# A change to a kernel

A Trainium2 kernel in Tile. Each change is traced through the code before it is run; then its result is given, and at the end why.

## The reference

~~~python
import numpy as np
import jax
import jax.numpy as jnp
def _softmax(x, axis=-1):
    return jax.nn.softmax(x, axis=axis)
def _gelu(x):
    return jax.nn.gelu(x, approximate=True)
def _silu(x):
    return jax.nn.silu(x)
def _sigmoid(x):
    return jax.nn.sigmoid(x)
def _layernorm(x, axis=-1, eps=1e-05):
    m = jnp.mean(x, axis=axis, keepdims=True)
    v = jnp.var(x, axis=axis, keepdims=True)
    return (x - m) / jnp.sqrt(v + eps)
def _scatter_add(tgt, idx, src, axis=0):
    return tgt.at[idx].add(src)
def _segment_sum(src, seg, n):
    return jax.ops.segment_sum(src, seg, n)
kernel_name = 'mk_gnn_preln_d2_gnn_r8_89a80f'
def setup_inputs(seed: int=0):
    np.random.seed(seed)
    _w = jnp.asarray
    def _rec_inputs():
        import jax
        import jax.numpy as jnp
        _gk = jax.random.key(seed)
        x = -0.0005121 + 1.001 * jax.random.normal(jax.random.fold_in(_gk, 1), (6250, 64), jnp.float32)
        _s = jax.random.randint(jax.random.fold_in(_gk, 2), (100000,), 0, 6250, jnp.int32)
        _d = jax.random.randint(jax.random.fold_in(_gk, 3), (100000,), 0, 6250, jnp.int32)
        _loop = jnp.arange(6250, dtype=jnp.int32)
        src = jnp.concatenate([_s, _d, _loop])
        dst = jnp.concatenate([_d, _s, _loop])
        _o = jnp.argsort(dst, stable=True)
        src = src[_o]
        dst = dst[_o]
        edge_attr_64 = 0.000189758 + 1.00013 * jax.random.normal(jax.random.fold_in(_gk, 11), (206250, 64), jnp.float32)
        edge_weight = jax.random.uniform(jax.random.fold_in(_gk, 13), (206250,), jnp.float32, 0.0, 0.999998)
        return (x, src, dst, edge_attr_64, edge_weight)
    x, src, dst, edge_attr_64, edge_weight = _rec_inputs()
    def _L0_gnn_setup():
        import jax, jax.numpy as jnp
        import numpy as np
        N, E = (6250, 100000)
        NODE_D, EDGE_D, HID = (64, 64, 64)
        key = jax.random.key(seed)
        ks = jax.random.split(key, 12)
        node_features = jax.random.normal(ks[0], (N, NODE_D), dtype=jnp.float32)
        edge_index = jax.random.randint(ks[1], (2, E), 0, N, dtype=jnp.int64)
        edge_features = jax.random.normal(ks[2], (E, EDGE_D), dtype=jnp.float32)
        s = 0.05
        W1 = jax.random.normal(ks[3], (NODE_D + EDGE_D, HID), dtype=jnp.float32) * s
        b1 = jax.random.normal(ks[4], (HID,), dtype=jnp.float32) * s
        W2 = jax.random.normal(ks[5], (HID, HID), dtype=jnp.float32) * s
        b2 = jax.random.normal(ks[6], (HID,), dtype=jnp.float32) * s
        U1 = jax.random.normal(ks[7], (NODE_D + HID, HID), dtype=jnp.float32) * s
        c1 = jax.random.normal(ks[8], (HID,), dtype=jnp.float32) * s
        U2 = jax.random.normal(ks[9], (HID, NODE_D), dtype=jnp.float32) * s
        c2 = jax.random.normal(ks[10], (NODE_D,), dtype=jnp.float32) * s
        return {'node_features': node_features, 'edge_index': edge_index, 'edge_features': edge_features, 'W1': W1, 'b1': b1, 'W2': W2, 'b2': b2, 'U1': U1, 'c1': c1, 'U2': U2, 'c2': c2}
    _L0_gnn_all = _L0_gnn_setup()
    _L0_gnn_in = {k: v for k, v in _L0_gnn_all.items() if k in ('W1', 'b1', 'W2', 'b2', 'U1', 'c1', 'U2', 'c2')}
    del _L0_gnn_all
    def _L1_gnn_setup():
        import jax, jax.numpy as jnp
        import numpy as np
        N_NODES = 6250
        N_EDGES = 100000
        D_FEAT = 64
        key = jax.random.key(seed)
        k1, k2, k3 = jax.random.split(key, 3)
        x = jax.random.normal(k1, (N_NODES, D_FEAT), dtype=jnp.float32)
        eidx = jax.random.randint(k2, (2, N_EDGES), 0, N_NODES, dtype=jnp.int64)
        enorm = jax.random.uniform(k3, (N_EDGES,), dtype=jnp.float32)
        return {'x': x, 'eidx': eidx, 'enorm': enorm}
    _L1_gnn_all = _L1_gnn_setup()
    _L1_gnn_in = {k: v for k, v in _L1_gnn_all.items() if k in ()}
    del _L1_gnn_all
    return {'x': x, 'src': src, 'dst': dst, 'edge_attr_64': edge_attr_64, 'edge_weight': edge_weight, 'L0_gnn_W1': _L0_gnn_in['W1'], 'L0_gnn_b1': _L0_gnn_in['b1'], 'L0_gnn_W2': _L0_gnn_in['W2'], 'L0_gnn_b2': _L0_gnn_in['b2'], 'L0_gnn_U1': _L0_gnn_in['U1'], 'L0_gnn_c1': _L0_gnn_in['c1'], 'L0_gnn_U2': _L0_gnn_in['U2'], 'L0_gnn_c2': _L0_gnn_in['c2']}
def reference(x, src, dst, edge_attr_64, edge_weight, L0_gnn_W1, L0_gnn_b1, L0_gnn_W2, L0_gnn_b2, L0_gnn_U1, L0_gnn_c1, L0_gnn_U2, L0_gnn_c2):
    import jax
    import jax.numpy as jnp
    def _L0_gnn_ref(node_features, edge_index, edge_features, W1, b1, W2, b2, U1, c1, U2, c2):
        import jax, jax.numpy as jnp
        import numpy as np
        N, E = (6250, 100000)
        NODE_D, EDGE_D, HID = (64, 64, 64)
        src = edge_index[0]
        dst = edge_index[1]
        src_features = node_features[src]
        msg_input = jnp.concatenate([src_features, edge_features], axis=-1)
        h = jax.nn.relu(msg_input @ W1 + b1)
        messages = h @ W2 + b2
        aggregated = jax.ops.segment_sum(messages, dst, num_segments=node_features.shape[0])
        update_input = jnp.concatenate([node_features, aggregated], axis=-1)
        g = jax.nn.relu(update_input @ U1 + c1)
        new_node_features = g @ U2 + c2
        return new_node_features
    def _L1_gnn_ref(x, eidx, enorm):
        import jax, jax.numpy as jnp
        import numpy as np
        N_NODES = 6250
        N_EDGES = 100000
        D_FEAT = 64
        sidx, tidx = (eidx[0], eidx[1])
        message = x[sidx] * enorm[:, None]
        res = jax.ops.segment_sum(message, tidx, num_segments=x.shape[0])
        return res
    edge_index = jnp.stack([src, dst])
    h = jnp.maximum(_layernorm(x, axis=-1), 0.0)
    x = x + _L0_gnn_ref(h, edge_index, edge_attr_64, L0_gnn_W1, L0_gnn_b1, L0_gnn_W2, L0_gnn_b2, L0_gnn_U1, L0_gnn_c1, L0_gnn_U2, L0_gnn_c2)
    h = jnp.maximum(_layernorm(x, axis=-1), 0.0)
    x = x + _L1_gnn_ref(h, edge_index, edge_weight)
    return x
_drawn_inputs = setup_inputs
def setup_inputs(seed=0):
    import zlib
    import numpy as np
    out = dict(_drawn_inputs(seed))
    spreads = {}
    factors = {'edge_attr_64': 3.034, 'L0_gnn_c1': 4.032, 'L0_gnn_b1': 2.75}
    for name, (base, spread) in spreads.items():
        noise = np.random.default_rng([zlib.crc32(name.encode()), seed]).standard_normal(out[name].shape)
        drawn = base * np.exp(spread * noise) if base else spread * noise
        out[name] = jnp.asarray(drawn.astype(out[name].dtype))
    for name, factor in factors.items():
        out[name] = (out[name] * factor).astype(out[name].dtype)
    return out
~~~

## The kernel

This version passes the check below. Parts that the changes do not touch are left out, as marked.

~~~python
from contextlib import ExitStack
import numpy as np
import concourse.bass as bass
from concourse import mybir
from concourse.masks import make_identity
from concourse._compat import with_exitstack
F32 = mybir.dt.float32
BF16 = mybir.dt.bfloat16
F16 = mybir.dt.float16
I16 = mybir.dt.int16
I32 = mybir.dt.int32
AF = mybir.ActivationFunctionType
ALU = mybir.AluOpType
AX = mybir.AxisListType
PSUM = bass.MemoryType.PSUM
DRAM = bass.MemoryType.DRAM
P = 128
D = 64
W = 64
CT = 16
HC = CT // 2
SC = 4 * CT
# ... lines 23 to 32 stand in the diff
CF = 2
TR = 11
GBUF = 5
FILL = 2
SLICE = 5
HP = 800
GB = (4, 4, 8, 8, 8, 8)
EQ = 231
A_END = 0.84
SINGLE = 3
QC = 4 * BC
UC = 64
# ... lines 45 to 47 left out
class Dims:
    def __init__(self, n, e):
        self.n, self.e = n, e
        self.nb = -(-n // P)
        self.np_ = self.nb * P
        self.t = -(-e // P)
        self.nch = -(-(self.t + 2) // CT)
# ... lines 55 to 110 left out
def gnn(ctx: ExitStack, tc, dm: Dims, a, out):
    nc = tc.nc
    NB, NPD, TP, NCH, NCK, NPR = dm.nb, dm.np_, dm.tp, dm.nch, dm.nchunk, dm.npair
    BANKS = dm.banks
    NPB = -(-NPR // P)
    NU = NPD // UC
    UPC = BC // UC
    cp = ctx.enter_context(tc.tile_pool(name="cp", bufs=1))
    dr = ctx.enter_context(tc.tile_pool(name="dr", bufs=1, space=DRAM))
    st = ctx.enter_context(tc.tile_pool(name="st", bufs=2))
    ident = cp.tile([P, P], F32, name="ident")
    make_identity(nc, ident)
    iot_i = cp.tile([P, P], I32, name="iot_i")
    nc.gpsimd.iota(iot_i, pattern=[[1, P]], base=0, channel_multiplier=0)
    pb98_i = cp.tile([P, NPB], I32, name="pb98_i")
    nc.gpsimd.iota(pb98_i, pattern=[[2 * NB * P, NPB]], base=0, channel_multiplier=2 * NB)
    cmp_i = cp.tile([P, NB], I32, name="cmp_i")
    nc.gpsimd.iota(cmp_i, pattern=[[P, NB]], base=0, channel_multiplier=1)
    iot = cp.tile([P, P], F32, name="iot")
    ident16 = cp.tile([P, P], F16, name="ident16")
    iot4 = cp.tile([P, P, 4], F16, name="iot4")
    iev4 = cp.tile([P, W // 2, 4], F16, name="iev4")
    ones = cp.tile([P, 1], F32, name="ones")
    nc.gpsimd.memset(ones, 1.0)
    ones16 = cp.tile([P, 1], F16, name="ones16")
    nc.gpsimd.memset(ones16, 1.0)
    pb98 = cp.tile([P, NPB], F32, name="pb98")
# ... lines 138 to 143 stand in the diff
    wb = cp.tile([D + 1, D], F32, name="wb")
# ... lines 145 to 158 stand in the diff
    etab = dr.tile([dm.ep, 3], F32, name="etab")
    JS = NB - SINGLE
    adr = [dr.tile([dm.cols(k) // UC, P, JS, UC], F32, name=f"adr{k}") for k in range(NCK)]
    asd = [dr.tile([P, SINGLE, min(QC, NPD - q)], F32, name=f"asd{q}") for q in range(0, NPD, QC)]
    def gather(to, table, idx):
        nc.gpsimd.indirect_dma_start(
            out=to, out_offset=None, in_=table, in_offset=bass.IndirectOffsetOnAxis(ap=idx, axis=0)
        )
    gp = ctx.enter_context(tc.tile_pool(name="gp", bufs=GBUF))
    ip = ctx.enter_context(tc.tile_pool(name="ip", bufs=2))
    srcs = {}
    def load_src(k):
        if k < dm.nsc:
            srcs[k] = ip.tile([P, SC], I32, tag="src", name="src")
            nc.scalar.dma_start(srcs[k], a["src_c"][k])
    def gathers(c):
        if c == 0:
            load_src(0)
# ... lines 177 to 185 stand in the diff
    for first, end, step in OFFS:
        for c in range(max(8, int(first * NCH)), int(end * NCH) - 1, step):
            lead[c] = min(step, c - offs[-1]) if offs else step
            offs.append(c)
    gs = {c: gathers(c) for c in range(raw)}
    def half(k):
        return slice((k % 2) * D, (k % 2) * D + D)
    def layer_norm(x, k, tag, pool, sq_tag):
        s = st.tile([P, k], F32, tag=f"{tag}s", name=f"{tag}s", bufs=3)
        nc.vector.tensor_reduce(s, x, axis=AX.X, op=ALU.add)
        nc.vector.tensor_scalar(s, s, -1.0 / D, None, op0=ALU.mult)
        nc.vector.tensor_tensor(x, x, s[:, :, None].to_broadcast([P, k, D]), op=ALU.add)
        yield
        sq = pool.tile([P, k, D], F32, tag=sq_tag, name="lnsq")
        nc.scalar.activation(sq, x, AF.Square)
        yield
        ve = st.tile([P, k], F32, tag=f"{tag}ve", name=f"{tag}ve")
        nc.vector.tensor_reduce(ve, sq, axis=AX.X, op=ALU.add)
        nc.vector.tensor_scalar(ve, ve, 1.0 / D, EPS, op0=ALU.mult, op1=ALU.add)
        yield
        sd = st.tile([P, k], F32, tag=f"{tag}sd", name=f"{tag}sd")
# ... lines 207 to 227 left out
    def rstd_end(mv, k, tag, ve, sd):
        r = root_end(k, tag, ve, sd)
        nm = st.tile([P, k], F32, tag=f"{tag}nm", name=f"{tag}nm")
        nc.vector.scalar_tensor_tensor(nm, mv[:, :, 0], -1.0, r, op0=ALU.mult, op1=ALU.mult)
        return r, nm
    def stats(mv, s, tag):
        bs = st.tile([P, 6], F32, tag=f"{tag}bs", name=f"{tag}bs", bufs=4)
        nc.vector.bn_stats(bs, s)
        nc.vector.bn_aggr(mv, bs)
    def update_loads(k, pool):
        b0, nb = BANKS[k]
        n0, nk = b0 * P, nb * P
        hb = pool.tile([D, BC], F32, tag="hb", name="hb", bufs=1)
        q0, q1 = b0 // 2 * P, -(-(b0 + nb) // 2) * P
        for r in range(2):
            if nb > 1 or b0 % 2 == r:
                nc.sync.dma_start(
                    hb[:, :nk].rearrange("d (q r n) -> d q r n", r=min(2, nb), n=P)[:, :, r if nb > 1 else 0, :],
                    htd[half(r), q0:q1].rearrange("d (q n) -> d q n", n=P),
                )
# ... lines 248 to 259 stand in the diff
            nc.tensor.matmul(
                pn[:, i * D : (i + 1) * D], gt[:, i * P : (i + 1) * P], u2c, start=True, stop=True
            )
        xs = xb[:, :nb, :]
        nc.vector.tensor_tensor(xs, pn[:, : nb * D].rearrange("p (b d) -> p b d", d=D), xs, op=ALU.add)
        mv = st.tile([P, nb, 2], F32, tag="umv", name="umv")
        for i in range(nb):
            stats(mv[:, i, :], xs[:, i, :], "u")
        rs = rstd_of(mv, nb, "u")
        r, nm = rs()
        for i in range(nb):
# ... lines 271 to 277 stand in the diff
        tc.tile_pool(name="pre", bufs=2) as pre,
        tc.tile_pool(name="prep", bufs=2, space=PSUM) as prep,
        tc.manual_schedule(engines={mybir.EngineType.DVE, mybir.EngineType.Activation, mybir.EngineType.PE}),
    ):
        x_nm = pre.tile([P, NB, D], F32, name="x_nm", bufs=1)
        groups = []
        for n in GB + (NB,):
            g0 = groups[-1][1] if groups else 0
            if g0 < NB:
                groups.append((g0, min(NB, g0 + n)))
        w1a, w1b = (cp.tile([P, P], F32, name=n) for n in ("w1a", "w1b"))
        for w in (w1a, w1b):
            nc.vector.memset(w, 0.0)
        warm = st.tile([P, 1], F32, tag="warm", name="warm", bufs=1)
        nc.scalar.activation(warm, ones, AF.Sqrt)
        def load_x(i):
            g0, g1 = groups[i]
            (nc.scalar if i % 2 else nc.sync).dma_start(x_nm[:, g0:g1, :], a["xb"][:, g0:g1, :])
        for i in range(len(groups)):
            load_x(i)
        for h in range(2):
# ... lines 299 to 304 stand in the diff
        nc.scalar.dma_start(wst, a["ws"].to_broadcast([P, TP]))
        for h in range(2):
            nc.sync.dma_start(w1b[half(h), half(h)], a["w1"][D : 2 * D])
        u1a = cp.tile([D, D], F32, name="u1a")
        nc.sync.dma_start(u1a, a["u1"][0:D])
        u1b = cp.tile([D, D], F32, name="u1b")
        nc.sync.dma_start(u1b, a["u1"][D : 2 * D])
        u2c = cp.tile([D + 1, D], F32, name="u2c")
        nc.sync.dma_start(u2c[:D], a["u2"])
        nc.sync.dma_start(u2c[D : D + 1], a["c2"])
        w2t = cp.tile([D, D + 1], F32, name="w2t")
        nc.sync.dma_start(w2t[:, :D], a["w2t"])
        nc.sync.dma_start(w2t[:, D : D + 1], a["b2"])
        c1 = cp.tile([D, 1], F32, name="c1")
# ... lines 319 to 323 left out
        def transpose(k):
            pt = prep.tile([P, BC], F32, tag="pt", name="pt", bufs=3)
            hb = hbs[k] = pre.tile([P, BC], F32, tag="hb", name="hb", bufs=3)
# ... lines 327 to 330 left out
            for n in (2, 1):
                js = [i for i, q in enumerate(pairs(k)) if q[1] == n]
                if js:
                    to = slice(js[0] * P, (js[-1] + 1) * P)
                    nc.scalar.copy(hb[: n * D, to], pt[: n * D, to])
                    nc.sync.dma_start(htd[: n * D, k * BC + to.start : k * BC + to.stop], hb[: n * D, to])
        def table(k):
            n8 = min(NB, 8 * k + 8) - 8 * k
            hb = hbs.pop(k)
            pp = prep.tile([P, 8, D], F32, tag="pp", name="pp")
            for i, (b, n) in enumerate(pairs(k)):
                nc.tensor.matmul(
                    pp[:, 2 * i : 2 * i + n, :],
                    hb[: n * D, i * P : (i + 1) * P],
                    w1a[: n * D, : n * D],
# ... lines 346 to 348 left out
            tb = pre.tile([P, 8, D], F32, tag="tb", name="tb", bufs=3)
            nc.vector.tensor_tensor(
                tb[:, :n8, :], pp[:, :n8, :], b1b[:, None, :].to_broadcast([P, n8, D]), op=ALU.add
            )
# ... lines 353 to 358 stand in the diff
        for i in range(len(groups) + 3):
            step(i)
            step(i)
            step(i - 1)
# ... lines 363 to 370 left out
        assert kp == NK8
        nc.vector.tensor_copy(iot, iot_i)
        nc.vector.tensor_tensor(dsr16, di, wst, op=ALU.subtract)
        nc.vector.tensor_copy(iot4, iot[:, :, None].to_broadcast([P, P, 4]))
        nc.vector.tensor_scalar(iev4, iot4[:, : W // 2, :], 2.0, None, op0=ALU.mult)
        nc.vector.tensor_copy(ident16, ident)
        nc.vector.tensor_copy(pb98, pb98_i)
        nc.vector.tensor_copy(cmp16, cmp_i[:, :, None].to_broadcast([P, NB, 4]))
# ... lines 379 to 387 stand in the diff
            nc.vector.tensor_reduce(f1, v, axis=AX.X, op=red)
            nc.vector.tensor_scalar(fl[:, j : j + 1], f1, lim, None, op0=op)
        flag(0, dsr16, ALU.min, ALU.is_lt, 0.0)
        flag(1, dsr16, ALU.max, ALU.is_ge, float(W))
    def edge_tables(pool):
        nq = -(-TP // EQ)
        mm = pool.tile([P, 3, nq], F32, tag="mm", name="mm", bufs=1)
        for q in range(nq):
            x0, x1 = q * EQ, min(TP, (q + 1) * EQ)
            n = x1 - x0
            t = pool.tile([P, 8 * EQ + 1], F32, tag="ar", name="et")
# ... lines 399 to 402 left out
            nc.scalar.dma_start(dri, a["dst_r"][:, x0 : x1 + 1])
            nc.scalar.dma_start(sri, a["src_r"][:, x0:x1])
            nc.scalar.dma_start(wri, a["w_r"][:, x0:x1])
            nc.vector.tensor_scalar(hi, sri, 7, None, op0=ALU.arith_shift_right)
            nc.vector.scalar_tensor_tensor(e3[:, :, 1], dri[:, :n], float(NB), hi, op0=ALU.mult, op1=ALU.add)
# ... lines 408 to 415 left out
        for j, (red, op, lim) in enumerate(
            ((ALU.min, ALU.is_lt, 0.0), (ALU.min, ALU.is_le, -WMAX), (ALU.max, ALU.is_ge, WMAX))
        ):
# ... lines 419 to 421 left out
    def windows(t, starts, unit):
        s, w = int(dm.ws[t]) // unit, W // unit
        res = []
        for k in range(len(starts) - 1):
            x0, x1 = max(s, starts[k]), min(s + w, starts[k + 1])
# ... lines 427 to 429 left out
    nwin, pwin = {}, {}
    last = {}
    node_starts = [b0 * P for b0, _ in BANKS] + [NPD]
    pair_starts = list(range(0, NPR, BC)) + [NPR]
    for t in range(TP):
        nwin[t] = windows(t, node_starts, 1)
        for k, x0, x1, o in windows(t, pair_starts, 2):
            pwin.setdefault(k, []).append((t, x0, x1, o))
        for k, *_ in nwin[t]:
            last[k] = t
    with ExitStack() as fs:
        pool = lambda n, b, **k: fs.enter_context(tc.tile_pool(name=n, bufs=b, **k))
        ep = pool("ep", 4)
        op = pool("op", 2)
        og = pool("og", 2)
        late = ExitStack()
        ar = late.enter_context(tc.tile_pool(name="ar", bufs=AR))
        pp, lp, sg = (late.enter_context(tc.tile_pool(name=n, bufs=2)) for n in ("ppp", "lp", "sg"))
        psq = pool("psq", 1, space=PSUM)
        psg = pool("psg", 1, space=PSUM)
        psa = pool("psa", 2, space=PSUM)
# ... lines 451 to 469 stand in the diff
            ps = psd.tile([P, BC], F32, tag="pd", name="pr")
            groups = {}
            for t, *rest in pwin[k]:
                groups.setdefault(t // (4 * CT), []).append((t, *rest))
# ... lines 474 to 480 stand in the diff
                    .rearrange("p (q i) -> p q i", i=4)[:, :, None, :]
                    .to_broadcast([P, n // 4, W // 2, 4]),
                    iev4[:, None, :, :].to_broadcast([P, n // 4, W // 2, 4]),
                    op=ALU.is_lt,
                )
                for t, x0, x1, o in ws:
                    j = t - g * 4 * CT
                    nc.tensor.matmul(
                        ps[0:1, x0:x1],
                        ones16,
                        cm[:, j // 4, o : o + x1 - x0, j % 4],
                        start=new,
                        stop=True,
                        skip_group_check=True,
                    )
                    new = False
            bs = pp.tile([1, BC], F32, tag="bs", name="bs", bufs=1)
            nc.sync.dma_start(bs[:, :n_], a["base"][:, BC * k : BC * k + n_])
            nc.vector.tensor_tensor(bs[:, :n_], ps[0:1, :n_], bs[:, :n_], op=ALU.add)
            pc = psw.tile([P, BC], F32, tag="pw", name="pc")
            for i in range(-(-n_ // P)):
                m = min(P, n_ - i * P)
                nc.tensor.matmul(pc[:m, i : i + 1], bs[:, i * P : i * P + m], ones[0:1], start=True, stop=True)
                b = k * BC // P + i
                nc.vector.tensor_scalar(
# ... lines 506 to 511 stand in the diff
            gather(pg[:m].rearrange("p e c -> p (e c)"), etab, rpi[:m, b : b + 1])
            ets[b] = pg
        def pair_block(b):
            m = min(P, NPR - b * P)
            pg = ets[b]
            p16 = pp.tile([P, 4, P], F16, tag="p16", name="p16")
            nc.vector.tensor_copy(p16[:m, 0, :], pg[:m, :, 0])
            nc.vector.tensor_scalar(
                p16[:m, 1, :], pg[:m, :, 1], pb98[:m, b : b + 1], 2000.0, op0=ALU.subtract, op1=ALU.min
            )
            nc.vector.tensor_scalar(p16[:m, 2, :], pg[:m, :, 2], WS, None, op0=ALU.mult)
# ... lines 523 to 530 stand in the diff
                nc.tensor.transpose(pt[:, s, :m], p16[:m, s, :], ident16[:m, :m])
            et = pp.tile([P, 4, P], F16, tag="et", name="et")
            nc.scalar.copy(et[:, :, :m], pt[:, :, :m])
            ets[b] = et
        done_banks = 0
# ... lines 536 to 546 left out
        def batch(u, h):
# ... lines 548 to 572 left out
            for q in range(4):
                fill(FILL)
                ps = psw.tile([P, NB, 8], F32, tag="pw", name="pw")
                for i in range(4):
                    to = ps[:, :, 2 * i : 2 * i + 2].rearrange("p h d -> p d h")
                    for s, w in enumerate(wh):
                        nc.tensor.matmul(
# ... lines 580 to 584 left out
                            skip_group_check=True,
# ... lines 586 to 599 left out
        def direct(u):
# ... lines 601 to 603 left out
            if nj:
# ... lines 605 to 609 left out
                to = outt[half(c), c // 2, ul * UC : (ul + 1) * UC]
# ... lines 611 to 629 left out
                t = (tail or ar).tile([P, 4 * UPC, UC], F32, tag="ar", name="ar")
# ... lines 631 to 648 left out
        def dense(item, v):
            b, parts = item
            j0, nj = BANKS[b]
            for p in sorted({c // 2 for cs in parts for c in cs}):
                two = [c for cs in parts for c in cs if c // 2 == p]
                pd = psd.tile([P, BC], F32, tag="pd", name="pd")
                for j in range(nj):
                    for c in two:
                        n = dm.cols(c)
                        nc.tensor.matmul(
                            pd[half(c), :n], h2[:, j0 + j, :], v[c][:, :, j, :], start=j == 0, stop=j == nj - 1
                        )
                    yield
                if len(two) == 2 and dm.cols(two[1]) == BC:
                    to = outt[:, two[0] // 2, :]
                    nc.vector.tensor_tensor(to, pd, to, op=ALU.add)
                else:
                    for c in two:
                        to = outt[half(c), c // 2, : dm.cols(c)]
                        nc.vector.tensor_tensor(to, pd[half(c), : dm.cols(c)], to, op=ALU.add)
        def finish(k, ac):
            nonlocal done_banks
# ... lines 671 to 678 stand in the diff
            for i in range(nb):
                nc.tensor.matmul(pd[half(c), i * P : (i + 1) * P], xb[:, i, :], ident, start=True, stop=True)
            done_banks = k + 1
            if not tail:
                queue.extend((k, c) for c in stored if avail[c] <= k < dm.single)
            to = outt[half(c), c // 2, o : o + nk]
            nc.vector.tensor_tensor(to, pd[half(c), :nk], to, op=ALU.add)
        def raw_rows(gh):
            for _ in layer_norm(gh, HC, "r", ar, "ar"):
                pass
            to = ar.tile([P, HC // 2 * P], F32, tag="ar", name="rawt")
            pt = psw.tile([P, BC], F32, tag="pw", name="pt")
            for i in range(HC // 2):
# ... lines 692 to 698 stand in the diff
        NPK = -(-NPR // BC)
        loads = []
        def tiles_of(c, h):
            n = max(0, min(HC, dm.t - c * CT - h * HC))
            return n, (n - OFF if c in offs and h == 1 else n)
        def load_ea(c, h):
            if c < NCH:
                n = HC // 2 * P
                eas[c, h] = ep.tile([P, n], F32, tag="ea", name="ea")
                i = nc.sync.dma_start(eas[c, h], a["ea_t"][c, :, h * n : (h + 1) * n]).ins
                with tc.issue_after(i):
                    some_loads((TL + h) // 2 if tail else 1)
        def q_products(c, h):
            n, ng = tiles_of(c, h)
            if not n:
# ... lines 714 to 763 stand in the diff
                    )
        k32s = {}
        def load_keys(c):
            n = OFF * P
            e0 = ((c + 1) * CT - OFF) * P
            k32s[c] = og.tile([P, n], I32, tag="k32", name="k32", bufs=1)
            nc.sync.dma_start(
                k32s[c], a["src_r"].rearrange("p t -> (p t)")[None, e0 : e0 + n].to_broadcast([P, n])
            )
        def product_gather(c):
            n = OFF * P
            k32 = k32s.pop(c)
            k16 = og.tile([P, n], I16, tag="k16", name="k16", bufs=1)
            nc.scalar.copy(k16, k32)
            kq = k16.rearrange("p (q i) -> p q i", i=4)[:, None, :, :]
            ps = psg.tile([P, n], F32, tag="pg", name="pgt")
            parts = list(range(0, NB, HG))
            for q, b0 in enumerate(parts):
                m = min(HG, NB - b0)
                sh = [P, m, n // 4, 4]
                o = og.tile([P, HG, n // 4, 4], F16, tag="ohg", name="ohg")
# ... lines 785 to 804 left out
            g = og.tile([P, n], F32, tag="gtt", name="gtt", bufs=1)
# ... lines 806 to 855 left out
        for c in range(NCH):
# ... lines 857 to 859 left out
            with tc.high_priority(offset=HP):
# ... lines 861 to 866 left out
                for k in sorted(acc):
                    assert len(acc) <= 2
                    if last[k] < (c + 1) * CT or c == NCH - 1:
                        finish(k, acc.pop(k))
# ... lines 871 to 874 left out
            if c == 0:
                edge_tables(ar)
# ... lines 877 to 879 left out
            for u in units:
# ... lines 881 to 884 left out
                store(u)
                fill(100)
                fills.append(direct(u))
            while gathered < min(NPB, 4 * min(c + 1, NPK)) and 4 * (gathered - 1) <= upto[c]:
# ... lines 889 to 895 stand in the diff
                    pace = -(-NPS // lead[o])
            advance_products(pace)
            for o in offs:
                if c + 1 + lead[o] == o:
# ... lines 900 to 902 left out
            for k in range(len(BANKS)):
                if k >= done_banks and k not in fin and last[k] < (c + 2) * CT and len(uloads) < 2:
                    uloads[k] = update_loads(k, op)
                    fin.add(k)
# ... lines 907 to 923 left out
    with ExitStack() as ss:
        sp = ss.enter_context(tc.tile_pool(name="sp", bufs=1))
        psg = ss.enter_context(tc.tile_pool(name="psg", bufs=2, space=PSUM))
        pss = ss.enter_context(tc.tile_pool(name="pss", bufs=2, space=PSUM))
        f1 = sp.tile([P, 1], F32, name="f1")
        nc.vector.tensor_reduce(f1, fl, axis=AX.X, op=ALU.add)
# ... lines 930 to 936 stand in the diff
            bas_i = sp.tile([P, NB], I32, name="bas_i")
            nc.gpsimd.iota(bas_i, pattern=[[P, NB]], base=0, channel_multiplier=0)
            bas = sp.tile([P, NB], F32, name="bas")
            nc.vector.tensor_copy(bas, bas_i)
# ... lines 941 to 944 left out
            src_i = sp.tile([P, dm.nsc, SC], I32, name="src_i")
            nc.sync.dma_start(src_i, a["src_c"].rearrange("s p t -> p s t"))
            src_i = src_i.rearrange("p s t -> p (s t)")
            def one(first, cols, i, ea):
                r = sp.tile([P, D + 1], F32, tag="r", name="r")
                nc.vector.memset(r[:, D : D + 1], 1.0)
                g = sp.tile([P, D], F32, tag="sg", name="sg")
                gather(g, tab if first else tab2, cols["ic"][:, i : i + 1])
                if first:
                    pq = pss.tile([P, BC], F32, tag="pd", name="pq")
# ... lines 955 to 961 stand in the diff
                db = sp.tile([P, NB], F32, tag="db", name="db")
                nc.vector.tensor_tensor(db, cols["dc"][:, i : i + 1].to_broadcast([P, NB]), bas, op=ALU.subtract)
                for b0 in range(0, NB, BG):
                    b1 = min(NB, b0 + BG)
                    oh = sp.tile([P, BG, P], F32, tag="soh", name="soh", bufs=2)
                    nc.vector.tensor_tensor(
                        oh[:, : b1 - b0],
                        db[:, b0:b1, None].to_broadcast([P, b1 - b0, P]),
                        iot[:, None, :].to_broadcast([P, b1 - b0, P]),
# ... lines 971 to 973 left out
                    for b in range(b0, b1):
                        nc.tensor.matmul(pg[:, b - b0, :], oh[:, b - b0, :], r, start=True, stop=True)
                    nc.vector.tensor_tensor(agg[:, b0:b1, :], pg[:, : b1 - b0, :], agg[:, b0:b1, :], op=ALU.add)
            def slow(first):
                nc.vector.memset(agg, 0.0)
                with tc.For_i(0, TP, CT) as t0:
                    ea = None
                    if first:
                        ea = sp.tile([P, HC * P], F32, tag="sea", name="sea")
                        nc.sync.dma_start(ea, a["ea_t"].rearrange("c f e -> (c f) e")[bass.ds(t0 * (P // CT), P), :])
                    cols = {}
                    for nm, dt, v in (("ic", I32, src_i), ("dc", F32, dst_i), ("wc", F32, w_f)):
                        cols[nm] = sp.tile([P, CT], dt, tag=nm, name=nm)
                        nc.vector.tensor_copy(cols[nm], v[:, bass.ds(t0, CT)])
                    for i in range(CT):
                        one(first, cols, i, ea)
                for k, (b0, nb) in enumerate(BANKS):
                    n0, nk = b0 * P, nb * P
                    hb, xb = update_loads(k, sp)
                    if not first:
                        nc.sync.dma_start(
                            xb[:, :nb, :], xtab[n0 : n0 + nk, :].rearrange("(b p) d -> p b d", p=P)
                        )
                        ab = agg[:, b0 : b0 + nb, :D]
                        nc.vector.tensor_tensor(ab, ab, xb[:, :nb, :], op=ALU.add)
                    pt = psg.tile([P, BC], F32, tag="pg", name="pt")
                    for i in range(nb):
                        nc.tensor.transpose(pt[: D + 1, i * P : (i + 1) * P], agg[:, b0 + i, :], ident)
# ... lines 1002 to 1008 stand in the diff
            slow(True)
            slow(False)
def arrays_of(inputs, dm):
    f = lambda k: np.ascontiguousarray(inputs[k])
    arrays = host_inputs(f("x"), f("src"), f("dst"), f("edge_attr_64"), f("edge_weight"), dm)
    arrays["w1"] = f("L0_gnn_W1")
    arrays["w2t"] = np.ascontiguousarray(f("L0_gnn_W2").T)
# ... lines 1016 to 1022 left out
def nodes_of(o, dm):
    o = o.reshape(2, D, -1, BC).transpose(2, 0, 3, 1).reshape(-1, D)
# ... lines 1025 to 1031 left out
    dm = Dims(n, inputs["src"].shape[0])
# ... lines 1033 to 1043 left out
~~~

## The check

Each version is built for the chip and then run in the instruction-level simulator with its race detector on. The run must end, and the outputs must be finite and agree with the reference within bounds. A version can fail by a data race, a semaphore race, a deadlock, NaN or inf, wrong values, a read of memory that it has not written, or a refusal by the build. The simulator fills memory that was never written with NaN and refuses most reads of bytes that still belong to an earlier tile. Tile gives a tile its slot at its first write; tiles of one tag take their slots in the order in which the code first writes them, while other ready work may be reordered; a deadlock over slots is found when the kernel is built.

## Change 1, to the kernel above

~~~diff
--- before.py
+++ after.py
@@ -23,10 +23,14 @@
 RAW = 3
 BC = 512
 HG = 3
+LOV = 0
+RTS = 3
 OFF = 4
 OFFS = ((0.12, 1.0, 6),)
 NACT = 5
-PMAX = 60000.0
+RS = 2.0**7
+RMAX = 60000.0
+HI = 1.0 - 2.0**-11
 AR = 4
 TL = 4
 LAG = 5
@@ -138,6 +142,13 @@
     cmp16 = cp.tile([P, NB, 4], I16, name="cmp16")
     cneg = cp.tile([P, NB], F32, name="cneg")
     two_i = cp.tile([P, D], F32, name="two_i")
+    minus16 = cp.tile([P, P], F16, name="minus16")
+    onesr = cp.tile([1, P], F32, name="onesr")
+    nc.gpsimd.memset(onesr, 1.0)
+    degs = cp.tile([P, NPB, 3], F32, name="degs")
+    nc.gpsimd.memset(degs, 0.0)
+    wb2 = cp.tile([P, D], F32, name="wb2")
+    bub = cp.tile([P, D], F32, name="bub")
     dsr16 = cp.tile([P, TP], F16, name="dsr16")
     outt = cp.tile([P, (NCK + 1) // 2, BC], F32, name="outt")
     h2 = cp.tile([P, NB, D], F32, name="h2")
@@ -145,14 +156,11 @@
     gt = cp.tile([D + 1, BC], F32, name="gt")
     nc.gpsimd.memset(gt[D : D + 1], 1.0)
     bad_i = cp.tile([1, 1], I32, name="bad_i")
-    fl = cp.tile([P, 9 + NPB], F32, name="fl")
+    fl = cp.tile([P, 6 + NPB + len(BANKS)], F32, name="fl")
     nc.gpsimd.memset(fl, 0.0)
-    rts = []
-    for j in range(3):
-        r = cp.tile([P, HC, D + 1], F32, name=f"rt{j}")
-        nc.gpsimd.memset(r[:, :, D : D + 1], 1.0)
-        rts.append(r)
+    rts = [cp.tile([P, HC, 2, D], F16, name=f"rt{j}") for j in range(RTS)]
     tab = dr.tile([NPD, D], F32, name="tab")
+    tabs = dr.tile([NPD, 2 * D], F16, name="tabs")
     tab2 = dr.tile([NPD, D], F32, name="tab2")
     xtab = dr.tile([NPD, D], F32, name="xtab")
     htd = dr.tile([P, -(-NB // 2) * P], F32, name="htd")
@@ -177,9 +185,11 @@
         if c * CT % SC == CT:
             load_src(c * CT // SC + 1)
         g = gp.tile([P, CT, D], F32, tag="g", name="g")
+        if c >= raw:
+            g = g.bitcast(F16)
         for i in range(min(CT - OFF if c in offs else CT, dm.t - c * CT)):
             t = c * CT + i
-            gather(g[:, i, :], a["x"] if c < raw else tab, srcs[t // SC][:, t % SC : t % SC + 1])
+            gather(g[:, i, :], a["x"] if c < raw else tabs, srcs[t // SC][:, t % SC : t % SC + 1])
         return g
     raw = min(RAW, dm.t // CT)
     offs, lead = [], {}
@@ -248,12 +258,27 @@
         xb = pool.tile([P, 4, D], F32, tag="xb", name="xb")
         nc.sync.dma_start(xb[:, :nb, :], a["xb"][:, b0 : b0 + nb, :])
         return hb, xb
-    def update(k, aggt, hb, xb, psp, slow=False):
+    def update(k, aggt, hb, xb, psp, fast=True):
         b0, nb = BANKS[k]
         n0, nk = b0 * P, nb * P
         ps = psp.tile([P, BC], F32, tag="pd", name="pu")
-        nc.tensor.matmul(ps[:D, :nk], wb, aggt, start=True, stop=False)
-        nc.tensor.matmul(ps[:D, :nk], u1a, hb[:, :nk], start=False, stop=True)
+        nc.tensor.matmul(ps[:D, :nk], wb2 if fast else wb, aggt, start=True, stop=False, skip_group_check=True)
+        for b in range(b0 // 2, (b0 + nb + 1) // 2) if fast else ():
+            p0, p1 = max(0, n0 // 2 - b * P), min(P, (n0 + nk) // 2 - b * P)
+            to = ps[:D, :nk].rearrange("f (p d) -> f p d", d=2)
+            q = b * P + p0 - n0 // 2
+            for d in range(2):
+                db = st.tile([P, D], F32, tag="db", name="db")
+                nc.scalar.activation(db, bub, AF.Copy, scale=degs[:, b, 1 + d : 2 + d])
+                nc.tensor.matmul(
+                    to[:, q : q + p1 - p0, d],
+                    db,
+                    ident[:, p0:p1],
+                    start=False,
+                    stop=False,
+                    skip_group_check=True,
+                )
+        nc.tensor.matmul(ps[:D, :nk], u1a, hb[:, :nk], start=False, stop=True, skip_group_check=True)
         nc.scalar.activation(gt[:D, :nk], ps[:D, :nk], AF.Relu, bias=c1)
         pn = psp.tile([P, BC], F32, tag="pd", name="pn")
         for i in range(nb):
@@ -271,7 +296,7 @@
             nc.scalar.activation(
                 h2[:, b0 + i, :], xs[:, i, :], AF.Relu, bias=nm[:, i : i + 1], scale=r[:, i : i + 1]
             )
-        if slow:
+        if not fast:
             for to, v in ((tab2, h2[:, b0 : b0 + nb, :]), (xtab, xs)):
                 nc.sync.dma_start(to[n0 : n0 + nk, :].rearrange("(b p) d -> p b d", p=P), v)
     with (
@@ -299,6 +324,7 @@
             nc.sync.dma_start(w1a[half(h), half(h)], a["w1"][0:D])
         b1b = cp.tile([P, D], F32, name="b1b")
         nc.sync.dma_start(b1b, a["b1"].to_broadcast([P, D]))
+        b1r = cp.tile([1, HC, D], F32, name="b1r")
         di = pre.tile([P, TP], I32, name="di", bufs=1)
         nc.scalar.dma_start(di, a["dst_t"])
         wst = pre.tile([P, TP], F32, name="wst", bufs=1)
@@ -353,6 +379,15 @@
             nc.sync.dma_start(
                 tab[8 * k * P : (8 * k + n8) * P, :].rearrange("(b p) d -> p b d", p=P), tb[:, :n8, :]
             )
+            t2 = pre.tile([P, 8, 2, D], F16, tag="t2", name="t2", bufs=3)
+            nc.scalar.activation(t2[:, :n8, 0, :], tb[:, :n8, :], AF.Copy, scale=RS)
+            nc.vector.scalar_tensor_tensor(
+                t2[:, :n8, 1, :], tb[:, :n8, :], RS, t2[:, :n8, 0, :], op0=ALU.mult, op1=ALU.subtract
+            )
+            nc.sync.dma_start(
+                tabs[8 * k * P : (8 * k + n8) * P, :].rearrange("(b p) d -> p b d", p=P),
+                t2[:, :n8].rearrange("p b s d -> p b (s d)"),
+            )
         lns = [layer_norm(x_nm[:, g0:g1, :], g1 - g0, f"l{i}", pre, "lnsq") for i, (g0, g1) in enumerate(groups)]
         step = lambda i: next(lns[i], None) if 0 <= i < len(lns) else None
         kt = kp = 0
@@ -379,9 +414,17 @@
         nc.vector.tensor_scalar(cneg, cmp_i, -1.0, None, op0=ALU.mult)
         for h in range(2):
             nc.vector.tensor_copy(two_i[half(h), :], ident[half(h), half(h)])
-        psw = prep.tile([D + 1, D], F32, name="psw", bufs=1)
-        nc.tensor.matmul(psw, w2t, u1b, start=True, stop=True)
-        nc.vector.tensor_copy(wb, psw)
+        nc.vector.tensor_scalar(minus16, ident, -1.0, None, op0=ALU.mult)
+        nc.vector.tensor_scalar(w1b, w1b, RS, None, op0=ALU.mult)
+        nc.vector.tensor_scalar(b1r, b1b[0:1, None, :].to_broadcast([1, HC, D]), RS, None, op0=ALU.mult)
+        psw = prep.tile([P, 3, D], F32, name="psw", bufs=1)
+        nc.tensor.matmul(psw[: D + 1, 0, :], w2t, u1b, start=True, stop=True)
+        nc.vector.tensor_copy(wb, psw[: D + 1, 0, :])
+        for h in range(2):
+            nc.tensor.matmul(psw[half(h), 1, :], w2t[:, :D], u1b, start=True, stop=True)
+        nc.vector.tensor_scalar(wb2, psw[:, 1, :], 1 / RS, None, op0=ALU.mult)
+        nc.tensor.matmul(psw[:, 2, :], w2t[:, D : D + 1].to_broadcast([D, P]), u1b, start=True, stop=True)
+        nc.vector.tensor_copy(bub, psw[:, 2, :])
         nc.vector.memset(outt, 0.0)
         f1 = pre.tile([P, 1], F32, name="f1", bufs=1)
         def flag(j, v, red, op, lim):
@@ -451,19 +494,19 @@
         psw = pool("psw", 2, space=PSUM)
         psd = pool("psd", 2, space=PSUM)
         tab16 = og.tile([P, NB, 2, D], F16, name="tab16", bufs=1)
-        def split_table():
-            for q, b0 in enumerate(range(0, NB, 32)):
+        def load_table():
+            for b0 in range(0, NB, 32):
                 n = min(32, NB - b0)
-                t = ar.tile([P, 32, D], F32, tag="ar", name="tbl")[:, :n, :]
-                nc.sync.dma_start(t, tab[b0 * P : (b0 + n) * P, :].rearrange("(b p) d -> p b d", p=P))
-                for j, (red, op, lim) in enumerate(((ALU.min, ALU.is_le, -PMAX), (ALU.max, ALU.is_ge, PMAX))):
-                    f1 = og.tile([P, 1], F32, tag="f1", name="f1")
-                    nc.vector.tensor_reduce(f1, t, axis=AX.XY, op=red)
-                    nc.vector.tensor_scalar(fl[:, 5 + 2 * q + j : 6 + 2 * q + j], f1, lim, None, op0=op)
-                nc.vector.tensor_scalar(t, t, PMAX, -PMAX, op0=ALU.min, op1=ALU.max)
-                t16 = tab16[:, b0 : b0 + n]
-                nc.scalar.copy(t16[:, :, 0, :], t)
-                nc.vector.tensor_tensor(t16[:, :, 1, :], t, t16[:, :, 0, :], op=ALU.subtract)
+                t16 = tab16[:, b0 : b0 + n].rearrange("p b s d -> p b (s d)")
+                nc.sync.dma_start(t16, tabs[b0 * P : (b0 + n) * P, :].rearrange("(b p) d -> p b d", p=P))
+                yield
+        def table_range():
+            t = ar.tile([P, 32 * D], F32, tag="ar", name="sqs").bitcast(BF16)
+            f1 = og.tile([P, 1], F32, tag="f1", name="f1")
+            nc.scalar.activation(
+                t[:, : NB * D].rearrange("p (b d) -> p b d", d=D), tab16[:, :, 0, :], AF.Square, accum_out=f1
+            )
+            nc.vector.tensor_scalar(fl[:, 5:6], f1, RMAX * RMAX, None, op0=ALU.is_gt)
         rpi = cp.tile([P, NPB], I32, name="rpi")
         def row_starts(k):
             n_ = min(BC, NPR - BC * k)
@@ -474,7 +517,8 @@
             new = True
             for g, ws in groups.items():
                 n = min(4 * CT, TP - g * 4 * CT)
-                cm = op.tile([P, CT, W // 2, 4], F16, tag="oh", name="cm")
+                cm = ar.tile([P, 32 * D], F32, tag="ar", name="cm").bitcast(F16)
+                cm = cm.rearrange("p (q w i) -> p q w i", w=W // 2, i=4)
                 nc.vector.tensor_tensor(
                     cm[:, : n // 4],
                     dsr16[:, g * 4 * CT : g * 4 * CT + n]
@@ -506,6 +550,7 @@
                     rpi[:m, b : b + 1], pc[:m, i : i + 1], float(dm.ep - P), 0.0, op0=ALU.min, op1=ALU.max
                 )
         ets = {}
+        degrees = set()
         def pair_gather(b):
             m = min(P, NPR - b * P)
             pg = pp.tile([P, P, 3], F32, tag="pg", name="pg")
@@ -523,8 +568,21 @@
             nc.vector.scalar_tensor_tensor(
                 p16[:m, 3, :], pg[:m, :, 2], WS, p16[:m, 2, :], op0=ALU.mult, op1=ALU.subtract
             )
+            kc = pp.tile([P, P], F16, tag="kc", name="kc")
+            for d in range(2):
+                nc.vector.tensor_scalar(
+                    kc[:m],
+                    p16[:m, 1, :],
+                    float(NB * (2 - d)),
+                    None,
+                    op0=ALU.is_lt,
+                    op1=ALU.add,
+                    accum_out=degs[:m, b, d : d + 1],
+                )
+            nc.vector.tensor_tensor(degs[:m, b, 2:3], degs[:m, b, 0:1], degs[:m, b, 1:2], op=ALU.subtract)
+            degrees.add(b)
             nc.vector.tensor_scalar(
-                fl[:m, 9 + b : 10 + b], p16[:m, 1, P - 1 : P], float(2 * NB), None, op0=ALU.is_lt
+                fl[:m, 6 + b : 7 + b], p16[:m, 1, P - 1 : P], float(2 * NB), None, op0=ALU.is_lt
             )
             pt = psw.tile([P, 4, P], F16, tag="pw", name="pt16")
             for s in range(4):
@@ -671,8 +729,17 @@
             b0, nb = BANKS[k]
             nk = nb * P
             hb, xb = uloads.pop(k)
-            ag = op.tile([D + 1, BC], F32, tag="ag", name="ag", bufs=1)
-            nc.scalar.copy(ag[:, :nk], ac[: D + 1, :nk])
+            assert all(b in degrees for b in range(b0 // 2, (b0 + nb + 1) // 2))
+            ag = op.tile([P, BC], F32, tag="ag", name="ag", bufs=1)
+            nc.scalar.copy(ag[:, :nk], ac[:, :nk])
+            ok = op.tile([P, BC], BF16, tag="ok", name="ok", bufs=1)
+            fn = st.tile([P, 1], F32, tag="fn", name="fn")
+            nc.vector.tensor_scalar(
+                ok[:, :nk], ag[:, :nk], RMAX, None, op0=ALU.is_le, op1=ALU.add, accum_out=fn
+            )
+            nc.vector.tensor_scalar(
+                fl[:, 6 + NPB + k : 7 + NPB + k], fn, float(nk), None, op0=ALU.is_lt
+            )
             update(k, ag[:, :nk], hb, xb, psd)
             c, o = divmod(b0 * P, BC)
             pd = psd.tile([P, BC], F32, tag="pd", name="pd")
@@ -692,7 +759,7 @@
                 nc.tensor.transpose(
                     pt[:, i * P : (i + 1) * P], gh[:, 2 * i : 2 * i + 2, :].rearrange("p t d -> p (t d)"), ident
                 )
-            nc.scalar.copy(to, pt)
+            nc.scalar.activation(to, pt, AF.Copy, scale=RS)
             return to
         gtt = {}
         acc, uloads, eas, ohs, pqs = {}, {}, {}, {}, {}
@@ -714,50 +781,65 @@
                 return
             while ng < n and c not in gtt:
                 advance_products(1)
-            rt_ = raw_rows(gs[c][:, h * HC : h * HC + n, :]) if c < raw else None
+            gh = gs[c][:, h * HC : h * HC + n] if c < raw else gs[c][:, h * HC : h * HC + ng]
+            rt_ = raw_rows(gh) if c < raw else None
             pq = pqs[c, h] = psq.tile([P, HC, D], F32, tag="pq", name="pq")
+            def mm(to, l, r_, start=False):
+                nc.tensor.matmul(to, l, r_, start=start, stop=True, skip_group_check=True)
             for i in range(-(-n // 2)):
-                to = pq[:, 2 * i : 2 * i + 2, :]
-                nc.tensor.matmul(to, eas[c, h][:, i * P : (i + 1) * P], w1b, start=True, stop=c >= raw, skip_group_check=2 * i >= ng)
+                mm(pq[:, 2 * i : 2 * i + 2, :], eas[c, h][:, i * P : (i + 1) * P], w1b, i == 0)
                 if c < raw:
-                    nc.tensor.matmul(to, rt_[:, i * P : (i + 1) * P], w1a, start=False, stop=True)
+                    mm(pq[:, 2 * i : 2 * i + 2, :], rt_[:, i * P : (i + 1) * P], w1a)
                 for j in range(2 * i, 2 * i + 2) if 2 * i >= ng else ():
                     o = (j - ng) * P
-                    nc.tensor.matmul(pq[:, j, :], gtt[c][:, o : o + P], two_i, start=False, stop=True, skip_group_check=True)
+                    mm(pq[:, j, :], gtt[c][:, o : o + P], two_i)
+            if c < raw:
+                mm(pq[:, :n, :], onesr, b1r[:, :n, :])
+            else:
+                for s in range(2):
+                    mm(pq[:, :ng, :], ident16, gh[:, :, s * D : (s + 1) * D])
         def messages(c, h):
             n, ng = tiles_of(c, h)
             if not n:
                 return
-            gh = gs[c][:, h * HC : h * HC + n, :]
             pq = pqs.pop((c, h))
             r = rts[(2 * c + h) % len(rts)]
-            add = b1b[:, None, :].to_broadcast([P, n, D]) if c < raw else gh[:, :ng]
-            nc.vector.tensor_tensor(gh[:, :ng], pq[:, :ng], add, op=ALU.add)
-            nc.scalar.activation(r[:, :ng, :D], gh[:, :ng], AF.Relu)
-            if ng < n:
-                nc.scalar.activation(r[:, ng:n, :D], pq[:, ng:n], AF.Relu)
+            if LOV and (2 * c + h) % LOV == 0:
+                nc.scalar.activation(r[:, :n, 0, :], pq[:, :n], AF.Relu)
+                nc.vector.scalar_tensor_tensor(
+                    r[:, :n, 1, :], pq[:, :n], 0.0, r[:, :n, 0, :], op0=ALU.max, op1=ALU.subtract
+                )
+            else:
+                nc.scalar.activation(r[:, :n, 0, :], pq[:, :n], AF.Relu, scale=HI)
+                nc.tensor.matmul(
+                    pq[:, :n], minus16, r[:, :n, 0, :], start=False, stop=True, skip_group_check=True
+                )
+                nc.scalar.activation(r[:, :n, 1, :], pq[:, :n], AF.Relu)
         def one_hots(c):
-            nt = min(CT, dm.t - c * CT)
-            ohs[c] = op.tile([P, CT, W], F32, tag="oh", name="oh")
+            nq = -(-min(CT, dm.t - c * CT) // 4)
+            ohs[c] = op.tile([P, CT // 4, W, 4], F16, tag="oh", name="oh")
+            sh = [P, nq, W, 4]
             nc.vector.tensor_tensor(
-                ohs[c][:, :nt],
-                dsr16[:, c * CT : c * CT + nt, None].to_broadcast([P, nt, W]),
-                iot[:, None, :W].to_broadcast([P, nt, W]),
+                ohs[c][:, :nq],
+                dsr16[:, c * CT : c * CT + 4 * nq]
+                .rearrange("p (q i) -> p q i", i=4)[:, :, None, :]
+                .to_broadcast(sh),
+                iot4[:, None, :W, :].to_broadcast(sh),
                 op=ALU.is_equal,
             )
         def sums(c, h):
             n, _ = tiles_of(c, h)
             r = rts[(2 * c + h) % len(rts)]
             for i in range(n):
-                t = c * CT + h * HC + i
-                for k, x0, x1, o in nwin[t]:
+                j = h * HC + i
+                for k, x0, x1, o in nwin[c * CT + j]:
                     new = k not in acc
                     if new:
                         acc[k] = psa.tile([P, BC], F32, tag="acc", name="acc")
                     nc.tensor.matmul(
-                        acc[k][: D + 1, x0:x1],
-                        r[:, i, :],
-                        ohs[c][:, h * HC + i, o : o + x1 - x0],
+                        acc[k][:, x0:x1],
+                        r[:, i].rearrange("p s d -> p (s d)"),
+                        ohs[c][:, j // 4, o : o + x1 - x0, j % 4],
                         start=new,
                         stop=True,
                         skip_group_check=True,
@@ -889,7 +971,9 @@
                 pair_gather(gathered)
                 gathered += 1
             if offs and c == max(0, offs[0] - lead[offs[0]] - 3):
-                split_table()
+                for _ in load_table():
+                    pass
+                table_range()
             for o in offs:
                 if c + lead[o] == o:
                     pgs.append(product_gather(o))
@@ -930,7 +1014,7 @@
         pb = pss.tile([P, BC], F32, tag="pd", name="pb")
         nc.tensor.matmul(pb[0:1, 0:1], f1, ones, start=True, stop=True)
         nc.vector.tensor_copy(bad_i, pb[0:1, 0:1])
-        bad = nc.values_load(bad_i[0:1, 0:1], min_val=0, max_val=P * (9 + NPB))
+        bad = nc.values_load(bad_i[0:1, 0:1], min_val=0, max_val=P * (6 + NPB + len(BANKS)))
         with tc.If(bad != 0):
             agg = sp.tile([P, NB, D + 1], F32, name="agg")
             BG = 7
@@ -955,7 +1039,7 @@
                     nc.tensor.matmul(
                         pq[:, :D], ea[half(i), i // 2 * P : i // 2 * P + P], w1b[half(i), half(i)], start=True, stop=True
                     )
-                    nc.vector.tensor_tensor(g, pq[:, :D], g, op=ALU.add)
+                    nc.vector.scalar_tensor_tensor(g, pq[:, :D], 1 / RS, g, op0=ALU.mult, op1=ALU.add)
                     nc.scalar.activation(r[:, :D], g, AF.Relu)
                 else:
                     nc.vector.tensor_tensor(r[:, :D], g, cols["wc"][:, i : i + 1].to_broadcast([P, D]), op=ALU.mult)
@@ -1002,7 +1086,7 @@
                     ag = sp.tile([D + 1, BC], F32, tag="sag", name="sag")
                     nc.vector.tensor_copy(ag[:, :nk], pt[: D + 1, :nk])
                     if first:
-                        update(k, ag[:, :nk], hb, xb, pss, slow=True)
+                        update(k, ag[:, :nk], hb, xb, pss, fast=False)
                     else:
                         k_, o = divmod(n0, BC)
                         nc.sync.dma_start(out[half(k_), k_ // 2, o : o + nk], ag[:D, :nk])
~~~

### Trace

1. Hunks in order.
 - Constants: PMAX goes; RS=128, RMAX=60000, HI=1-2^-11, RTS=3 and LOV=0 arrive.
 - `cp` gains minus16, onesr, degs, wb2, bub. `fl` becomes 6+NPB+len(BANKS) wide. `rts` become F16 [P,8,2,64]. DRAM `tabs` is [NPD,128] F16.
 - `gathers` bitcasts g to F16 for c>=raw and reads `tabs`.
 - `update` takes 128-row aggregates with `wb2`, and adds degree-times-bias matmuls.
 - `table` writes t2 and `tabs`. w1b and b1r are scaled. psw becomes [P,3,D].
 - `split_table` becomes `load_table` and `table_range`. cm moves from tag "oh" to tag "ar".
 - `pair_block` counts degrees. `finish` checks range. `raw_rows` scales its copy.
 - q_products, messages, one_hots and sums move to F16 hi/lo pairs.
 - Slow path: 1/RS, fast=False, new max_val.

2. Scale by RS. The pq bank holds three contributions. w1b is multiplied by RS in place once, after its DMA. Table rows give t2 hi = f16(RS·tb) and lo = RS·tb − hi, with b1 already inside tb. For c<raw, `raw_rows` scales the rows by RS against an unscaled w1a, and `mm(pq[:, :n, :], onesr, b1r[:, :n, :])` adds RS·b1. For the OFF tiles, tab16 is now loaded straight from tabs, so gtt is scaled too, and two_i adds the two halves. All paths carry 128; `wb2` divides by RS. The slow path uses w1b with 1/RS against unscaled tab. Scales are consistent.

3. gathers. g is [P,16,64] F32; the bitcast gives [P,16,128] F16, 256 bytes a tile, equal to a tabs row. Are all slots read also written? T=1612, NCH=ceil(1614/16)=101. offs are 12,18,…,96, none being chunk 100. At c=12, 12 tiles are gathered; h=1 has n=8, ng=4, and reads tiles 8..11 only. At c=100, t−1600=12, so h=1 has n=ng=4. Every read tile was gathered. `tabs` is a DRAM tile whose 49 blocks are written by the table loop (8 each, the last 1), so the dependency is tracked on it.

4. pq accumulation. pq is 8×64 fp32 = 2048 bytes, exactly one bank. Only i==0 has start=True. The Trainium skill's PSUM page says first_mm clears bits over the whole bank, and a later write without it overwrites where the bit is clear. So i=1..3 overwrite their own columns, and the two ident16 matmuls (hi, then lo) add over columns already set. At c=12, h=1, i=2,3 write w1b columns, then two_i adds to j=4..7. TensorE writes land in issue order. No second start=True reaches the bank while it is open.

5. messages. LOV=0, so the else branch runs. hi = f16(relu(HI·x)); rounding error is at most 2^-11 relative, so hi does not exceed x in the normal range. `minus16` adds −hi to the same pq columns, all with bits set, and the second Relu writes x−hi. For negative x, hi=0 and the residual is clipped to 0. ACT reads, PE writes, ACT reads the same tile: Tile orders each pair, so no bank collision follows. A half-precision lo of about x·2^-10 keeps roughly 20 bits.
 Could psq with bufs=1 deadlock, because messages now needs PE before pq is released? The call order of q_products and messages is left out. The printed context shows no manual schedule on this part, so a ready PE matmul is not stuck behind one waiting for a slot. Nothing printed forms a cycle.

6. one_hots and sums. The tile is [P,4,64,4] F16; index j//4, j%4 matches the (q i) split of dsr16. At c=100, nq=3 covers 12 columns, and sums reads j up to 11. Integers below 128 are exact in F16. lhsT r[:, i] as (s d) is 128 wide, output is acc[:, x0:x1] on 128 partitions, with rhs F16 as well. Both halves 0 and 1 of r are written for all n. The start=new scheme on acc is unchanged per column and now spans four quadrants, all cleared by the first matmul.

7. Degrees. p16 row 1 is dst·NB + (src>>7) minus the pair base, capped at 2000, exact in F16. d=0 counts keys below 2NB=98, the whole pair; d=1 counts keys below 49, the even node; slot 2 is the difference, the odd node. update uses slots 1+d: even for d=0, odd for d=1. Edges start at the row start and are sorted by dst, so negative keys do not appear. A pair above 127 edges raises fl[6+b].
 For the last block m=3136−24·128=64; degs rows 64..127 keep the memset zeros. accum_out is F32 although kc is F16, so the sum itself is not low precision.

8. update indices. With b0=4, nb=4: n0=512, blocks 2,3; b=2 gives p0=0, p1=128, q=0; b=3 gives q=128. Output columns 2p+d up to 511. A final single bank b0=48: block 24, p1=3136−3072=64. lhsT db [128,64], rhs ident columns: out[f,p]=bub[f]·deg[p]. bub comes from w2t's b2 column broadcast times u1b, the same row on each partition. wb2 stacks W2·U1b twice at partitions 0 and 64, so hi and lo rows add. The strided matmuls use start=False after the wb2 matmul set every column in :nk. u1a is last. db has two slots, read by the next PE matmul; no loop.

9. finish. The assert needs pair blocks traced before their bank closes. pair_block's call is left out. Tiles per 512-node bank are about 8 chunks, while units (98) must be paced to about 0.84·101 chunks, so blocks lead banks. The printed lines give no contradiction. ag is [P,BC], read from all 128 acc rows, which step 6 showed written. fl index 6+NPB+k ends at 5+NPB+len(BANKS), inside the tile; max_val follows. Flags 0..5 no longer meet the pair flags.

10. Range checks must stay quiet. Table values scaled are tens to hundreds; 3136 squares sum far below 3.6e9. Aggregates of about 33 messages of mean near 0.5 times 128 are a few thousand, below 60000. bf16 squares go to a dead buffer of 4096 elements, 3136 used.

11. Slots and space. cm in "ar": 8192 bytes, 4096 F16, shaped 32×32×4, with n//4<=16 used; it matches the size of other ar tiles. Each cm is read before the next is made. Row starts happen in the first few chunks. PSUM: psw in prep remains one bank; the main pools stay at 8.

12. New operands. GpSimd memsets touch SBUF only; DVE reads of pq disappear from messages. Stationary w2t with step 0 is F32 and within the array. Copy with a [P,1] scale is an ACTIVATE pointer scale. In manual order, t2's ACT half precedes the DVE subtract, after tb: no cycle.

13. The riskiest new access is the accumulate of −hi into pq between two ACT reads; the start on i==0 with full column coverage and Tile's tracking of the tile close it. Remaining doubt lies in the unseen call order for the assert and psq. The forecast is that the run passes.

Verdict before the run: it passes the check (chance of passing: 77 in 100).

### Result

The version passed the check.

## Why change 1 passed

A near version gave wrong values:

~~~text
output 0 (6250, 64): relative error 3.224e-01 (under 2e-2 is asked for); farthest at (5418, 39): 36.534732818603516 for 58.24897766113281
~~~

From that version to this one:

~~~diff
--- before.py
+++ after.py
@@ -788,5 +788,5 @@
                 nc.tensor.matmul(to, l, r_, start=start, stop=True, skip_group_check=True)
             for i in range(-(-n // 2)):
-                mm(pq[:, 2 * i : 2 * i + 2, :], eas[c, h][:, i * P : (i + 1) * P], w1b, True)
+                mm(pq[:, 2 * i : 2 * i + 2, :], eas[c, h][:, i * P : (i + 1) * P], w1b, i == 0)
                 if c < raw:
                     mm(pq[:, 2 * i : 2 * i + 2, :], rt_[:, i * P : (i + 1) * P], w1a)
~~~

The break point is the one-bank accumulator `pq`: 8×64 fp32 is 2048 bytes, so all pairs share one bank. The Trainium skill's PSUM page states the rule: a first matmul clears the written-bits of the whole bank, not its data, and a later matmul without the flag overwrites where the bit is clear and adds where it is set. With `i == 0` one clear opens the bank; pairs 1 to 3 find clear bits, overwrite their own columns and set them. Then `ident16`, `two_i`, `onesr` and `minus16` all add.

The near version passed `True` for every pair. For n=8 each start cleared the earlier pairs' bits, so after i=3 only columns 6 and 7 had theirs set. In a chunk with c>=raw and ng=8, the first `ident16` matmul then overwrote columns 0 to 5, dropping the edge product of six tiles; raw chunks likely kept only the bias there. That fits finite wrong values, 36.53 for 58.25, though the message names no instruction.

In the old kernel every pair also started with True. It was protected because gathered rows were added by a DVE `tensor_tensor`, and `w1a` and `two_i` followed their own pair's start before the next one.

On a chip. No chip run of this version is shown, and a pass in the simulator leaves that open.

The trace in hindsight. Step 4 decided it, with the whole-bank clear and full column coverage. One slip, in step 9: "Flags 0..5 no longer meet the pair flags" implies they once met; the old table flags ended at index 8 and pair flags began at 9. The recounted chunk, index, bank and byte numbers hold. Step 5 (call order around `psq`), step 9 (when `pair_block` runs) and step 11 (when row starts run) rested on left-out lines; the pass settles for the checker that no slot deadlock, failed assert or lack of space occurs.

To carry over. When a change moves an addition into PSUM after several column groups were started in one bank, check that only the first matmul in that bank carries the start flag, since each start clears the written-bits of the whole bank in the quadrants it writes.
